# A change to a kernel

A Trainium2 kernel in raw Bass. Each change is traced through the code before it is run; then its result is given, and at the end why.

## The kernel

This version passes the check below. Parts that the changes do not touch are left out, as marked.

~~~python
from contextlib import ExitStack
import concourse.bass as bass
from concourse import mybir
F32 = mybir.dt.float32
F32R = mybir.dt.float32r
BF16 = mybir.dt.bfloat16
ALU = mybir.AluOpType
ACT = mybir.ActivationFunctionType
AX_X = mybir.AxisListType.X
P = 128
B, S, D = 16, 128, 256
DC = D // P
# ... lines 13 to 15 left out
E, I = 16, 176
TOP = 6
NS = 2
NE = E + NS
UC = 2 * I
NW_UP = DC * NE * UC
HCOLS = NE * I
NCH = -(-HCOLS // P)
LAST = HCOLS - (NCH - 1) * P
NW_DN = NCH * D
SL_UP, SL_DN = NW_UP // B, NW_DN // B
NG = -(-NCH // 4)
EPS = 1e-5
MASKED = -1e30
SCRATCH = 7608
PAIRS = HD * HD
TURN_AT = {0: 5, 1: 8, 2: 11, 3: 14, 4: 16}
# ... lines 33 to 40 stand in the diff
def fixed(n):
    return Tile(n, n % 2, n // 2)
def looped(k, off):
    return Tile(k * 2 + off, off % 2, k + off // 2)
def later(t):
    return Tile(t.n + 1, 1 - t.p, t.half + t.p)
def wait(eng, sem, value):
# ... lines 48 to 61 stand in the diff
    out_heads = out.rearrange("b (h i) d -> h b i d", h=HS)
    with ExitStack() as ctx:
        def sb(name, shape, dt=F32):
            return ctx.enter_context(nc.sbuf_tensor(name, shape, dt))
        def bank(name):
            return ctx.enter_context(nc.psum_tensor(name, [P, 512], F32))
        def sem(name):
            return ctx.enter_context(nc.semaphore(name))
# ... lines 70 to 83 left out
        kv_hi = sb("kv_hi", [P, DC, B * PAIRS], F32R)
        kv_lo = sb("kv_lo", [P, DC, B * PAIRS], F32R)
# ... lines 86 to 105 left out
        comb = sb("comb", [P, 2, NE])
        scratch = sb("scratch", [P, SCRATCH])
        at = {"a": 0, "b": 0}
        def carve(stage, cols):
            first = at[stage]
            at[stage] += cols
            assert at[stage] <= SCRATCH
# ... lines 113 to 132 left out
        kv = carve("b", B * PAIRS)
# ... lines 134 to 176 left out
        scores_done = sem("scores_done")
# ... lines 178 to 180 left out
        pT_taken_v = sem("pT_taken_v")
        pT_taken_s = sem("pT_taken_s")
# ... lines 183 to 189 left out
        attn_vec = sem("attn_vec")
        attn_pool = sem("attn_pool")
# ... lines 192 to 194 left out
        q_stats = sem("q_stats")
        q_rstd = sem("q_rstd")
# ... lines 197 to 210 left out
        x3_stats = sem("x3_stats")
        x3_rstd = sem("x3_rstd")
# ... lines 213 to 220 left out
        silu_done = sem("silu_done")
        h_made = sem("h_made")
        h_turned = sem("h_turned")
        hT_hi_ready = sem("hT_hi_ready")
        hT_lo_ready = sem("hT_lo_ready")
        down_read = sem("down_read")
        out_made = sem("out_made")
        out_stored = sem("out_stored")
# ... lines 229 to 235 stand in the diff
        block = ctx.enter_context(nc.Block())
        def all_tiles(eng, tile):
            tile(fixed(0), None, fixed(1), fixed(2))
            with eng.Fori(0, (HS - 4) // 2) as k:
                for o in (1, 2):
                    tile(looped(k, o), looped(k, o - 1), looped(k, o + 1), looped(k, o + 2))
            tile(fixed(HS - 3), fixed(HS - 4), fixed(HS - 2), fixed(HS - 1))
            tile(fixed(HS - 2), fixed(HS - 3), fixed(HS - 1), None)
            tile(fixed(HS - 1), fixed(HS - 2), None, None)
        @block.sync
        def _(sp):
            def load_x(b):
                wait(sp, x_normed, b)
                sp.dma_start(x_in, x[b]).then_inc(x_loaded, 16)
            def load_stage(b):
                wait(sp, weights_split, b * 4)
                sp.dma_start(stage_up, w_up[:, bass.ds(b * SL_UP, SL_UP)]).then_inc(stage_loaded, 16)
                sp.dma_start(stage_dn, w_dn[:, bass.ds(b * SL_DN, SL_DN)]).then_inc(stage_loaded, 16)
            def load_res(b):
                wait(sp, x2_stored, b * 16)
                sp.dma_start(x_res, x[b]).then_inc(xres_loaded, 16)
            def store_x2(b):
                sp.wait_ge(x2_made, b + 1)
                sp.dma_start(x2_dram[bass.ds(b * S, S), :], x_res).then_inc(x2_stored, 16)
            load_x(0)
            sp.dma_start(w_lat, lat_down).then_inc(consts_loaded, 16)
            sp.dma_start(gb[:, :], lat_gb).then_inc(consts_loaded, 16)
            sp.dma_start(w_latup, lat_up).then_inc(consts_loaded, 16)
            sp.dma_start(w_out, w_o).then_inc(consts_loaded, 16)
            sp.dma_start(gw, gate_w).then_inc(consts_loaded, 16)
# ... lines 266 to 274 stand in the diff
                batch(b)
            load_res(B - 2)
            load_stage(B - 1)
            store_x2(B - 2)
            load_res(B - 1)
            store_x2(B - 1)
            sp.wait_ge(x2_stored, 16 * B)
            sp.wait_ge(weights_split, 4 * B)
            def load_x2(t):
                wait(sp, x3_made, t.n)
                sp.dma_start(x2_in, x2_heads[t.n]).then_inc(x2_loaded, 16)
            def load_toep(t):
                wait(sp, toep_lo_ready, t.n)
                sp.dma_start(toep_in, toep[t.n]).then_inc(toep_loaded, 16)
            def load_ctx(t):
                wait(sp, kv_made, t.n * 2)
                sp.dma_start(ctx_in, ctx_t[t.n]).then_inc(ctx_loaded, 16)
# ... lines 292 to 294 left out
            def tile(t, prev, nxt, after):
                if after:
                    load_toep(after)
                if prev:
                    store_out(prev)
                if after:
                    load_x2(after)
                    if not (isinstance(after.n, int) and after.n == HS - 1):
                        load_ctx(later(after))
            load_x2(fixed(0))
# ... lines 305 to 312 stand in the diff
            sp.wait_ge(out_stored, 16 * HS)
        @block.gpsimd
        def _(pool):
            g = nc.gpsimd
            g.memset(half_neg[:, :], -0.5).then_inc(attn_pool, 1)
            g.memset(eps[:, :], EPS).then_inc(attn_pool, 1)
            g.memset(ident[:, :], 0.0).then_inc(attn_pool, 1)
            g.memset(ident_b[:, :], 0.0).then_inc(attn_pool, 1)
            g.memset(causal[:, :], 0.0).then_inc(attn_pool, 1)
            g.memset(comb[:, :, E:NE], 1.0).then_inc(attn_pool, 1)
            g.memset(g_score[:, E:], -1.0).then_inc(attn_pool, 1)
            g.memset(vals[:, :, DH:DH + 1], 1.0).then_inc(attn_pool, 1)
            pool.wait_ge(attn_pool, 8)
            g.affine_select(out=ident[:, :], in_=ident[:, :], compare_op=ALU.not_equal, fill=1.0, base=0,
                            pattern=[[-1, P]], channel_multiplier=1).then_inc(consts_made, 1)
            g.affine_select(out=ident_b[:, :], in_=ident_b[:, :], compare_op=ALU.not_equal, fill=1.0, base=0,
                            pattern=[[-1, P]], channel_multiplier=1).then_inc(consts_made, 1)
            g.affine_select(out=causal[:, :].rearrange("p (h k) -> p h k", h=4),
                            in_=causal[:, :].rearrange("p (h k) -> p h k", h=4), compare_op=ALU.is_ge,
                            fill=MASKED, base=0, pattern=[[0, 4], [-1, P]],
                            channel_multiplier=1).then_inc(consts_made, 1)
            pool.wait_ge(consts_loaded, 16 * 5)
# ... lines 335 to 350 stand in the diff
                up = bass.ds(b * SL_UP, SL_UP)
                g.tensor_copy(wu_hi[:, up], stage_up).then_inc(weights_split, 1)
                pool.wait_ge(weights_split, b * 4 + 1)
                g.tensor_tensor(wu_lo[:, up], stage_up, wu_hi[:, up].bitcast(F32),
                                ALU.subtract).then_inc(weights_split, 1)
            def split_dn(b):
                dn = bass.ds(b * SL_DN, SL_DN)
                g.tensor_copy(wd_hi[:, dn], stage_dn).then_inc(weights_split, 1)
# ... lines 359 to 377 stand in the diff
                    pool.wait_ge(ctx_loaded, t.n * 16 + 16)
                c = ctx_in[:, lc * P:(lc + 1) * P].rearrange("p (b i) -> p b i", b=B)
                shape = [P, B, HD, HD]
                wait(pool, kv_lo_ready, t.n * 2 + lc)
                g.tensor_tensor(kv.rearrange("p (b j i) -> p b j i", b=B, j=HD), c.unsqueeze(3).broadcast_to(shape),
                                c.unsqueeze(2).broadcast_to(shape), ALU.mult).then_inc(kv_made, 1)
            def kv_rest(t, lc):
                pool.wait_ge(kv_hi_ready, t.n * 2 + lc + 1)
# ... lines 386 to 408 stand in the diff
        @block.scalar
        def _(act):
            a = nc.scalar
            def take_xnT(b):
                act.wait_ge(xn_turned, b + 1)
                wait(act, lat_done, b)
                a.copy(xnT, front_b[:, 0:D]).then_inc(xnT_ready, 1)
            def take_latT(b):
                act.wait_ge(lat_turned, b + 1)
                a.activation(latT, front_b[:, 3 * P:4 * P], ACT.Identity, bias=gb[:, 1:2],
# ... lines 419 to 425 stand in the diff
                wait(act, p_turned, b * 4 + r - 1)
                for s in range(4 * r, 4 * r + 4):
# ... lines 428 to 459 stand in the diff
                a.copy(kv_hi[:, lc, :], kv).then_inc(kv_hi_ready, 1)
            def take_qT(t):
                act.wait_ge(q_turned, t.n + 1)
                wait(act, conv_mixed, t.n * 4)
                a.copy(xqT, misc_b[:, 0:D]).then_inc(qT_ready, 1)
            def toep_round(t):
                act.wait_ge(toep_made, t.n + 1)
                wait(act, conv_done, t.n * 4)
                a.copy(t_hi[:, :], toep_in[:, 0:2 * P]).then_inc(toep_hi_ready, 1)
            def x3T_round(t):
                act.wait_ge(x3_turned, t.n + 1)
                a.copy(xT_hi[:, t.p, :, :], misc_b[:, 0:D].rearrange("p (c n) -> p c n", c=DC)).then_inc(xT_hi_ready, 1)
            def gate_exponent(t):
                act.wait_ge(gate_max, t.n + 1)
                a.activation(g_exp[:, :], misc_b[:, D:D + E], ACT.Exp, bias=g_max[:, 0:1]).then_inc(gate_exp, 1)
            def silu(t, e):
                act.wait_ge(up_done, t.n * NE + e + 1)
                a.activation(sil[:, (e % 3) * I:(e % 3 + 1) * I], up_b[e % 3][:, 0:I], ACT.Silu).then_inc(silu_done, 1)
            def h_round(t, grp):
                act.wait_ge(h_turned, t.n * NG + grp + 1)
                wait(act, down_read, t.n * NG + grp)
# ... lines 481 to 483 left out
                       turn_b[0:rows, 0:n * P].rearrange("p (c n) -> p c n", c=n)).then_inc(hT_hi_ready, 1)
            def tile(t, prev, nxt, after):
                for e in range(NE):
                    silu(t, e)
                    for grp, s in TAIL_TURN_AT.items():
                        if prev and s == e:
                            h_round(prev, grp)
# ... lines 491 to 513 stand in the diff
            all_tiles(act, tile)
            h_round(fixed(HS - 1), 5)
            h_round(fixed(HS - 1), 6)
# ... lines 517 to 528 stand in the diff
                wait(dve, xn_turned, b)
                v.tensor_scalar(xn, x_in, mv[:, 0:1], rstd[:, 0:1], ALU.subtract, ALU.mult).then_inc(x_normed, 1)
            def lat_statistics(b):
                dve.wait_ge(lat_done, b + 1)
# ... lines 533 to 539 stand in the diff
                ins.then_inc(lat_stats, 1)
            def norm_lat(b):
                dve.wait_ge(lat_rstd, b + 1)
                wait(dve, lat_turned, b)
                for i in range(2):
                    ins = v.tensor_scalar(lat_n[:, i * LAT:(i + 1) * LAT],
                                          front_b[:, 2 * P + i * LAT:2 * P + (i + 1) * LAT],
                                          mv2[:, i, 0:1], rstd2[:, i:i + 1], ALU.subtract, ALU.mult)
# ... lines 548 to 554 stand in the diff
                v.tensor_copy(vals[:, :, 0:DH],
                              qv_b[:, D:2 * D].rearrange("p (h c) -> p h c", h=H)).then_inc(v_taken, 1)
            def take_pT(b, r):
# ... lines 558 to 601 stand in the diff
                v.bn_aggr(mv[:, :], st[:, 0, :]).then_inc(done, 1)
            def norm_q(t, chain):
                dve.wait_ge(x2_loaded, t.n * 16 + 16)
                statistics(x2_in, q_stats, chain)
                dve.wait_ge(q_rstd, t.n + 1)
                v.tensor_scalar(xq, x2_in, mv[:, 0:1], rstd[:, 0:1], ALU.subtract, ALU.mult).then_inc(q_normed, 1)
            def toep_diag(t):
                w = toep_in
                dve.wait_ge(toep_loaded, t.n * 16 + 16)
                v.scalar_tensor_tensor(out=w[:, 0:P], in0=ident[:, :], scalar=w[:, 2 * P:2 * P + 1], in1=w[:, 0:P],
                                       op0=ALU.mult, op1=ALU.add).then_inc(toep_made, 1)
            def toep_rest(t):
# ... lines 614 to 620 stand in the diff
                dve.wait_ge(conv_done, t.n * 4 + u + 1)
                wait(dve, conv_mixed, t.n * 4 + u)
                shape = [P, B // 2, HD, HD]
                m = mixed.rearrange("p (b j i) -> p b j i", b=B // 2, j=HD)
                q = xqT[:, lc * P + n * 64:lc * P + (n + 1) * 64].rearrange("p (b i) -> p b i", b=B // 2)
                v.tensor_tensor(m, conv_b[u % 2][:, :].rearrange("p (b j i) -> p b j i", b=B // 2, j=HD),
                                q.unsqueeze(2).broadcast_to(shape), ALU.mult).then_inc(conv_taken, 1)
                dve.wait_ge(conv_taken, t.n * 4 + u + 1)
                v.tensor_reduce(conv_o[:, lc * P + n * 64:lc * P + (n + 1) * 64],
                                mixed.rearrange("p (o i) -> p o i", i=HD),
                                AX_X, ALU.add).then_inc(conv_mixed, 1)
            def make_x3(t, chain):
                dve.wait_ge(conv_turned, t.n + 1)
                wait(dve, out_stored, t.n * 16 - 16)
                v.tensor_tensor(x3[t.p], misc_b[:, 0:D], x2_in, ALU.add).then_inc(x3_made, 1)
                dve.wait_ge(x3_made, t.n + 1)
                statistics(x3[t.p], x3_stats, chain)
            def norm_x3(t):
                dve.wait_ge(x3_rstd, t.n + 1)
                v.tensor_scalar(x3n, x3[t.p], mv[:, 0:1], rstd[:, 0:1], ALU.subtract, ALU.mult).then_inc(x3_normed, 1)
# ... lines 641 to 644 left out
            def gating(t, chain):
# ... lines 646 to 648 left out
                chain.link(v.reduce_sum(g_sum[:, 0:1], g_exp[:, :], AX_X))
                chain.link(v.reciprocal(g_sum[:, 1:2], g_sum[:, 0:1]))
                chain.link(v.tensor_scalar(g_score[:, 0:E], g_exp[:, :], g_sum[:, 1:2], None, ALU.mult))
                hold(chain.base)
                chain.link(v.max(g_top[:, :], g_score[:, 0:E]))
                chain.link(v.memset(g_top[:, TOP:8], -1.0))
                hold(chain.base)
                chain.link(v.match_replace(g_rest[:, :], g_top[:, :], g_score[:, :], 0.0))
                chain.link(v.tensor_tensor(g_sel[:, :], g_score[:, 0:E], g_rest[:, 0:E], ALU.subtract))
                chain.link(v.reduce_sum(g_sum[:, 0:1], g_sel[:, :], AX_X))
                chain.link(v.tensor_scalar(g_sum[:, 0:1], g_sum[:, 0:1], 1e-20, None, ALU.add))
                chain.link(v.reciprocal(g_sum[:, 1:2], g_sum[:, 0:1]))
                chain.link(v.tensor_scalar(comb[:, t.p, 0:E], g_sel[:, :], g_sum[:, 1:2], None, ALU.mult))
            def hidden(t, e):
                dve.wait_ge(silu_done, t.n * NE + e + 1)
                grp = (I * (e + 1) - 1) // 512
                wait(dve, h_turned, t.n * NG - NG + grp + 1)
# ... lines 666 to 668 left out
            def h_rest(t, grp):
                dve.wait_ge(hT_hi_ready, t.n * NG + grp + 1)
                n = min(4, NCH - 4 * grp)
                rows = P if grp < NG - 1 else LAST
                v.tensor_tensor(hT_lo[0:rows, 0:n, :], turn_b[0:rows, 0:n * P].rearrange("p (c n) -> p c n", c=n),
                                hT_hi[0:rows, 0:n, :].bitcast(F32), ALU.subtract).then_inc(hT_lo_ready, 1)
            def finish(t):
# ... lines 676 to 684 stand in the diff
                        if prev and s == e:
                            h_rest(prev, grp)
# ... lines 687 to 723 stand in the diff
            finish(fixed(HS - 1))
        @block.tensor
        def _(pe):
            mm = nc.tensor.matmul
            def turn_x(b):
                pe.wait_ge(x_normed, b + 1)
                wait(pe, k_taken, b)
                for c in range(DC):
                    ins = nc.tensor.transpose(front_b[:, c * P:(c + 1) * P], xn[:, c * P:(c + 1) * P], ident[:, :])
                ins.then_inc(xn_turned, 1)
            def latents(b):
                pe.wait_ge(xnT_ready, b + 1)
                for c in range(DC):
                    ins = mm(front_b[:, 2 * P:3 * P], xnT[:, c * P:(c + 1) * P], w_lat[:, c * P:(c + 1) * P],
                             start=(c == 0), stop=(c == DC - 1))
                ins.then_inc(lat_done, 1)
            def turn_lat(b):
                pe.wait_ge(lat_normed, b + 1)
                nc.tensor.transpose(front_b[:, 3 * P:4 * P], lat_n, ident[:, :]).then_inc(lat_turned, 1)
            def keys(b):
                pe.wait_ge(latT_ready, b + 1)
                for v in range(2):
                    for c in range(DC):
                        o = (v * DC + c) * P
                        ins = mm(front_b[:, o:o + P], w_latup[LAT:, D + o:D + o + P], latT[LAT:, :],
                                 start=True, stop=True)
                ins.then_inc(k_done, 1)
            def values(b):
                pe.wait_ge(latT_ready, b + 1)
                wait(pe, q_taken, b)
                wait(pe, v_taken, b)
                mm(qv_b[:, D:2 * D], latT[LAT:2 * LAT, :], w_latup[LAT:2 * LAT, 0:D],
                   start=True, stop=True).then_inc(v_done, 1)
            def queries(b):
                pe.wait_ge(v_done, b + 1)
                for c in range(DC):
# ... lines 760 to 775 stand in the diff
                                     kT[rows, (v * DC + c) * P:(v * DC + c + 1) * P],
                                     start=False, stop=(c == 1 and v == 1), skip_group_check=True)
                ins.then_inc(scores_done, 1)
            def turn_p(b, r):
                pe.wait_ge(exp_done, b * 4 + r + 1)
                for s in range(4):
                    ins = nc.tensor.transpose(score_b[r][:, s * P:(s + 1) * P],
                                              probs[:, (4 * (r % 2) + s) * P:(4 * (r % 2) + s + 1) * P], ident[:, :])
                ins.then_inc(p_turned, 1)
            def weigh(b, r):
                if r == 0:
                    pe.wait_ge(v_taken, b + 1)
                    wait(pe, att_normed, b)
                if r < 3:
                    pe.wait_ge(pT_taken_v, b * 3 + r + 1)
                else:
                    pe.wait_ge(pT_taken_s, b + 1)
                for s in range(4):
                    h = 8 * (s // 2) + 2 * r + s % 2
                    o = h * (DH + 1)
# ... lines 796 to 846 stand in the diff
                mm(out_ap, s_hi, m_lo, start=False, stop=False)
                return mm(out_ap, s_lo, m_hi, start=False, stop=last)
            def turn_q(t):
                pe.wait_ge(q_normed, t.n + 1)
                wait(pe, gate_exp, t.n)
                for c in range(DC):
                    ins = nc.tensor.transpose(misc_b[:, c * P:(c + 1) * P], xq[:, c * P:(c + 1) * P], ident[:, :])
                ins.then_inc(q_turned, 1)
            def conv(t, u):
# ... lines 856 to 859 left out
                wait(pe, conv_taken, t.n * 4 + u - 1)
# ... lines 861 to 866 left out
            def turn_conv(t):
                pe.wait_ge(conv_mixed, t.n * 4 + 4)
                pe.wait_ge(qT_ready, t.n + 1)
                for c in range(DC):
                    ins = nc.tensor.transpose(misc_b[:, c * P:(c + 1) * P], conv_o[:, c * P:(c + 1) * P], ident[:, :])
                ins.then_inc(conv_turned, 1)
# ... lines 873 to 877 left out
            def gate(t):
                pe.wait_ge(xT_lo_ready, t.n + 1)
                for c in range(DC):
                    ins = three(misc_b[:, D:D + E], (xT_hi[:, t.p, c, :], xT_lo[:, t.p, c, :]),
                                (gw_hi[:, c * E:(c + 1) * E], gw_lo[:, c * E:(c + 1) * E]), c == 0, c == DC - 1)
                ins.then_inc(gate_done, 1)
            def up(t, e):
                if e == 0:
                    pe.wait_ge(xT_lo_ready, t.n + 1)
                wait(pe, h_made, t.n * NE + e - 2)
                for c in range(DC):
                    o = (c * NE + e) * UC
# ... lines 890 to 892 left out
            def turn_h(t, grp):
                last_expert = (min(512 * (grp + 1), HCOLS) - 1) // I
                pe.wait_ge(h_made, t.n * NE + last_expert + 1)
                wait(pe, hT_lo_ready, t.n * NG + grp)
# ... lines 897 to 901 left out
            def down(t, grp):
                pe.wait_ge(hT_lo_ready, t.n * NG + grp + 1)
                if grp == 0:
                    wait(pe, out_made, t.n)
# ... lines 906 to 910 left out
                ins.then_inc(down_read, 1)
            def tile(t, prev, nxt, after):
                for e in range(NE):
                    up(t, e)
                    for grp, s in TAIL_DOWN_AT.items():
                        if prev and s == e:
                            down(prev, grp)
# ... lines 918 to 924 stand in the diff
                            turn_h(prev, grp)
                    for grp, s in TURN_AT.items():
                        if s == e:
                            turn_h(t, grp)
# ... lines 929 to 940 stand in the diff
            for u in range(4):
                conv(t0, u)
            turn_conv(t0)
            turn_x3(t0)
            gate(t0)
            pe.wait_ge(weights_split, 4 * B)
            all_tiles(pe, tile)
            end = fixed(HS - 1)
# ... lines 949 to 953 left out
def kernel(x, ctx_2048, L0_attn_W_dq, L0_attn_W_uq, L0_attn_q_ln_g, L0_attn_q_ln_b, L0_attn_W_dkv, L0_attn_W_ukv,
# ... lines 955 to 960 left out
    a = {k: np.asarray(w) for k, w in dict(
        x=x, ctx=ctx_2048, wdq=L0_attn_W_dq, wuq=L0_attn_W_uq, qg=L0_attn_q_ln_g, qb=L0_attn_q_ln_b,
        wdkv=L0_attn_W_dkv, wukv=L0_attn_W_ukv, kg=L0_attn_kv_ln_g, kb=L0_attn_kv_ln_b, wo=L0_attn_W_o,
        taps=L0_xattn_ssm_kernel, skip=L0_xattn_D, gate=L0_ffn_gate_w, w13=L0_ffn_w13, w2=L0_ffn_w2,
# ... lines 965 to 978 left out
    ctx_t = a["ctx"].reshape(B, HS, HD, DC, P).transpose(1, 4, 3, 0, 2).reshape(HS, P, DC * P)
    s13 = a["sw13"].reshape(2, NS, I, D).transpose(1, 0, 2, 3).reshape(NS, UC, D)
    w13 = np.concatenate([a["w13"], s13], axis=0)
    w_up = w13.reshape(NE, UC, DC, P).transpose(3, 2, 0, 1).reshape(P, NW_UP)
    w2 = np.concatenate([a["w2"].transpose(0, 2, 1).reshape(E * I, D), a["sw2"].T,
                         np.zeros((NCH * P - HCOLS, D), f)], axis=0)
    arrays = dict(
        x=a["x"], ctx_t=ctx_t, lat_down=chunked(np.concatenate([a["wdq"], a["wdkv"]], axis=1)),
        lat_gb=np.stack([np.concatenate([a["qg"], a["kg"]]), np.concatenate([a["qb"], a["kb"]])], axis=1),
        lat_up=lat_up, w_o=chunked(a["wo"].T), toep=toep, gate_w=chunked(a["gate"].T), w_up=w_up, w_dn=chunked(w2))
# ... lines 989 to 991 left out
    out = nc.dram_tensor("out_x", (B, S, D), F32, kind="ExternalOutput").ap()
# ... lines 993 to 995 left out
~~~

## The check

Each version is built for the chip and then run in the instruction-level simulator with its race detector on. The run must end, and the outputs must be finite and agree with the reference within bounds. A version can fail by a data race, a semaphore race, a deadlock, NaN or inf, wrong values, a read of memory that it has not written, or a refusal by the build. The simulator fills memory that was never written with NaN and refuses most reads of bytes that still belong to an earlier tile. The race detector takes semaphore waits and drains, with what follows from them, as order. Queue order serves between TensorE's matmuls and transposes, except in the row-tile case below; on another engine it does not order a compute instruction's write after an earlier compute instruction's read, whatever the distance. It also counts as data races, when nothing orders them, two engines on one PSUM bank and 32-partition quadrant, reads included; two matmuls from different row tiles of one tiling mode into one bank and quadrant; and two Pool instructions in which different Q7 cores both read or both write the same 16 partitions, the cores being counted from each operand's start partition. A wait on an engine's compute instruction covers its earlier compute instructions. Most reads of SBUF or PSUM bytes last written under another tensor's name are refused, padding included.

## Change 1, to the kernel above

~~~diff
--- before.py
+++ after.py
@@ -33,8 +33,8 @@
 DOWN_AT = {0: 7, 1: 10, 2: 13, 3: 16}
 TAIL_TURN_AT = {5: 1, 6: 3}
 TAIL_DOWN_AT = {4: 0, 5: 3, 6: 5}
-CONV_AT = {0: 4, 1: 6, 2: 7, 3: 9}
-MIX_AT = {0: 6, 1: 7, 2: 9, 3: 10}
+CONV_AT = {0: 1, 1: 2, 2: 4, 3: 6}
+MIX_AT = {0: 3, 1: 4, 2: 6, 3: 8}
 class Tile:
     def __init__(self, n, p, half):
         self.n, self.p, self.half = n, p, half
@@ -48,14 +48,14 @@
     if not isinstance(value, int) or value > 0:
         eng.wait_ge(sem, value)
 class Chain:
-    def __init__(self, eng, sem, per, n):
-        self.eng, self.sem, self.base, self.per, self.k = eng, sem, n * per, per, 0
+    def __init__(self, eng, sem, base):
+        self.eng, self.sem, self.base, self.k = eng, sem, base, 0
     def link(self, ins):
         ins.then_inc(self.sem, 1)
         self.k += 1
         self.eng.wait_ge(self.sem, self.base + self.k)
-    def close(self):
-        assert self.k == self.per, (self.k, self.per)
+    def close(self, links):
+        assert self.k == links, (self.k, links)
 def build(nc, x, ctx_t, lat_down, lat_gb, lat_up, w_o, toep, gate_w, w_up, w_dn, out):
     x2_dram = nc.dram_tensor("x2_scratch", (B * S, D), F32).ap()
     x2_heads = x2_dram.rearrange("(b h i) d -> h b i d", b=B, h=HS)
@@ -229,7 +229,7 @@
         front_vec = sem("front_vec")
         front_pool = sem("front_pool")
         ATTN_CONSTS = 6
-        FRONT_LINKS = 14
+        FRONT_LINKS = 13
         def hold(value):
             if not isinstance(value, int):
                 nc.vector.memset(held[:, :], 0.0)
@@ -266,9 +266,9 @@
             load_stage(0)
             load_x(1)
             def batch(b):
-                load_res(b)
                 load_x(b + 2)
                 load_stage(b + 1)
+                load_res(b)
                 store_x2(b)
             batch(0)
             with sp.Fori(1, B - 2) as b:
@@ -305,8 +305,8 @@
             load_toep(fixed(0))
             load_ctx(fixed(0))
             load_toep(fixed(1))
+            load_ctx(fixed(1))
             load_x2(fixed(1))
-            load_ctx(fixed(1))
             load_ctx(fixed(2))
             all_tiles(sp, tile)
             store_out(fixed(HS - 1))
@@ -335,16 +335,16 @@
             g.tensor_copy(gw_hi[:, :], gw).then_inc(gw_split, 1)
             pool.wait_ge(gw_split, 1)
             g.tensor_tensor(gw_lo[:, :], gw, gw_hi[:, :].bitcast(F32), ALU.subtract).then_inc(gw_split, 1)
-            def rstd_x(b, k):
+            def rstd_x(b):
                 pool.wait_ge(x_stats, b + 1)
                 g.tensor_tensor(ve[:, 0:1], mv[:, 1:2], eps[:, 0:1], ALU.add).then_inc(attn_pool, 1)
-                pool.wait_ge(attn_pool, k + 1)
+                pool.wait_ge(attn_pool, b * 2 + 9)
                 g.tensor_tensor(rstd[:, 0:1], ve[:, 0:1], half_neg[:, 0:1], ALU.pow).then_inc(x_rstd, 1)
-            def rstd_lat(b, k):
+            def rstd_lat(b):
                 pool.wait_ge(x_rstd, b + 1)
                 pool.wait_ge(lat_stats, b + 1)
                 g.tensor_tensor(ve[:, :], mv2[:, :, 1], eps[:, :], ALU.add).then_inc(attn_pool, 1)
-                pool.wait_ge(attn_pool, k + 2)
+                pool.wait_ge(attn_pool, b * 2 + 10)
                 g.tensor_tensor(rstd2[:, :], ve[:, :], half_neg[:, :], ALU.pow).then_inc(lat_rstd, 1)
             def split_up(b):
                 pool.wait_ge(stage_loaded, b * 32 + 32)
@@ -359,19 +359,22 @@
                 pool.wait_ge(weights_split, b * 4 + 3)
                 g.tensor_tensor(wd_lo[:, dn], stage_dn, wd_hi[:, dn].bitcast(F32),
                                 ALU.subtract).then_inc(weights_split, 1)
-            rstd_x(0, 8)
-            rstd_lat(0, 8)
-            with pool.Fori(0, B - 1) as b:
-                rstd_x(b + 1, b * 2 + 10)
+            rstd_x(0)
+            rstd_lat(0)
+            rstd_x(1)
+            with pool.Fori(0, B - 2) as b:
+                rstd_lat(b + 1)
                 split_up(b)
-                rstd_lat(b + 1, b * 2 + 10)
+                rstd_x(b + 2)
                 split_dn(b)
-            split_up(B - 1)
-            split_dn(B - 1)
-            def rstd_of(t, stats, done, k):
+            rstd_lat(B - 1)
+            for b in (B - 2, B - 1):
+                split_up(b)
+                split_dn(b)
+            def rstd_of(t, stats, done):
                 pool.wait_ge(stats, t.n + 1)
                 g.tensor_tensor(ve[:, 0:1], mv[:, 1:2], eps[:, 0:1], ALU.add).then_inc(front_pool, 1)
-                pool.wait_ge(front_pool, t.n * 2 + k)
+                pool.wait_ge(front_pool, t.n * 2 + (1 if done is q_rstd else 2))
                 g.tensor_tensor(rstd[:, 0:1], ve[:, 0:1], half_neg[:, 0:1], ALU.pow).then_inc(done, 1)
             def make_kv(t, lc):
                 if lc == 0:
@@ -386,23 +389,23 @@
                 g.tensor_tensor(kv_lo[:, lc, :], kv, kv_hi[:, lc, :].bitcast(F32),
                                 ALU.subtract).then_inc(kv_lo_ready, 1)
             def tile(t, prev, nxt, after):
-                if nxt:
-                    rstd_of(nxt, q_stats, q_rstd, 1)
                 if after:
                     make_kv(after, 0)
                     kv_rest(after, 0)
                 if nxt:
-                    rstd_of(nxt, x3_stats, x3_rstd, 2)
+                    rstd_of(nxt, x3_stats, x3_rstd)
                 if after:
                     make_kv(after, 1)
                     kv_rest(after, 1)
-            rstd_of(fixed(0), q_stats, q_rstd, 1)
+                    rstd_of(after, q_stats, q_rstd)
+            rstd_of(fixed(0), q_stats, q_rstd)
             for lc in range(DC):
                 make_kv(fixed(0), lc)
                 kv_rest(fixed(0), lc)
             make_kv(fixed(1), 0)
             kv_rest(fixed(1), 0)
-            rstd_of(fixed(0), x3_stats, x3_rstd, 2)
+            rstd_of(fixed(0), x3_stats, x3_rstd)
+            rstd_of(fixed(1), q_stats, q_rstd)
             make_kv(fixed(1), 1)
             kv_rest(fixed(1), 1)
             all_tiles(pool, tile)
@@ -419,7 +422,7 @@
                              scale=gb[:, 0:1]).then_inc(latT_ready, 1)
             def take_k(b):
                 act.wait_ge(k_done, b + 1)
-                wait(act, scores_done, b)
+                wait(act, scores_done, b * 2)
                 a.copy(kT, front_b[:, :]).then_inc(k_taken, 1)
             def exps(b, r):
                 act.wait_ge(row_max, b * 4 + r + 1)
@@ -428,32 +431,38 @@
                     ins = a.activation(probs[:, (s % 8) * P:(s % 8 + 1) * P], score_b[r][:, (s % 4) * P:(s % 4 + 1) * P],
                                        ACT.Exp, bias=nmax[:, s:s + 1])
                 ins.then_inc(exp_done, 1)
-            def batch(b, nxt):
-                exps(b, 0)
-                if nxt is not None:
-                    take_xnT(nxt)
-                exps(b, 1)
+            def batch(b, n1, n2):
                 exps(b, 2)
+                if n1 is not None:
+                    take_latT(n1)
                 exps(b, 3)
-                if nxt is not None:
-                    take_latT(nxt)
                 act.wait_ge(p_turned, b * 4 + 4)
                 act.wait_ge(weighed, b * 4 + 2)
                 a.copy(probsT[:, 4 * P:8 * P], score_b[3][:, :]).then_inc(pT_taken_s, 1)
-                if nxt is not None:
-                    take_k(nxt)
+                if n1 is not None:
+                    take_k(n1)
                 act.wait_ge(att_turned, b + 1)
                 if isinstance(b, int) and b == 0:
                     act.wait_ge(gw_split, 2)
                 a.copy(attT, proj_b[:, 0:D]).then_inc(attT_ready, 1)
+                if n1 is not None:
+                    exps(n1, 0)
+                if n2 is not None:
+                    take_xnT(n2)
+                if n1 is not None:
+                    exps(n1, 1)
             act.wait_ge(consts_loaded, 16 * 5)
             take_xnT(0)
             take_latT(0)
             take_k(0)
-            batch(0, 1)
-            with act.Fori(1, B - 1) as b:
-                batch(b, b + 1)
-            batch(B - 1, None)
+            take_xnT(1)
+            exps(0, 0)
+            exps(0, 1)
+            batch(0, 1, 2)
+            with act.Fori(1, B - 2) as b:
+                batch(b, b + 1, b + 2)
+            batch(B - 2, B - 1, None)
+            batch(B - 1, None, None)
             def kv_round(t, lc):
                 act.wait_ge(kv_made, t.n * 2 + lc + 1)
                 wait(act, conv_done, t.n * 4)
@@ -491,23 +500,24 @@
                     for grp, s in TURN_AT.items():
                         if s == e:
                             h_round(t, grp)
-                    if nxt and e == 1:
+                    if nxt and e == 0:
                         take_qT(nxt)
-                    if nxt and e == 2:
-                        toep_round(nxt)
+                    if after and e == 7:
+                        kv_round(after, 0)
                     if after and e == 10:
-                        kv_round(after, 0)
-                    if after and e == 16:
+                        toep_round(after)
+                    if nxt and e == 12:
+                        x3T_round(nxt)
+                    if nxt and e == 14:
+                        gate_exponent(nxt)
+                    if after and e == 15:
                         kv_round(after, 1)
-                    if nxt and e == 15:
-                        x3T_round(nxt)
-                    if nxt and e == NE - 1:
-                        gate_exponent(nxt)
             take_qT(fixed(0))
             toep_round(fixed(0))
             kv_round(fixed(0), 0)
             kv_round(fixed(0), 1)
             kv_round(fixed(1), 0)
+            toep_round(fixed(1))
             x3T_round(fixed(0))
             gate_exponent(fixed(0))
             kv_round(fixed(1), 1)
@@ -517,12 +527,10 @@
         @block.vector
         def _(dve):
             v = nc.vector
-            def vec_links(b):
-                return 0 if isinstance(b, int) and b == 0 else b * 3 - 1
             def norm_x(b):
                 dve.wait_ge(x_loaded, b * 16 + 16)
                 v.bn_stats(st[:, 0, :], x_in).then_inc(attn_vec, 1)
-                dve.wait_ge(attn_vec, vec_links(b) + 1)
+                dve.wait_ge(attn_vec, 1 if isinstance(b, int) and b == 0 else b * 3)
                 hold(b)
                 v.bn_aggr(mv[:, :], st[:, 0, :]).then_inc(x_stats, 1)
                 dve.wait_ge(x_rstd, b + 1)
@@ -533,7 +541,7 @@
                 for i in range(2):
                     ins = v.bn_stats(st[:, i, :], front_b[:, 2 * P + i * LAT:2 * P + (i + 1) * LAT])
                 ins.then_inc(attn_vec, 1)
-                dve.wait_ge(attn_vec, vec_links(b) + 2)
+                dve.wait_ge(attn_vec, 2 if isinstance(b, int) and b == 0 else b * 3 + 1)
                 hold(b)
                 for i in range(2):
                     ins = v.bn_aggr(mv2[:, i, :], st[:, i, :])
@@ -548,7 +556,7 @@
                 ins.then_inc(lat_normed, 1)
             def take_q(b):
                 dve.wait_ge(qv_done, b + 1)
-                wait(dve, scores_done, b)
+                wait(dve, scores_done, b * 2)
                 v.tensor_scalar(qT, qv_b[:, 0:D], float(DH) ** -0.5, None, ALU.mult).then_inc(q_taken, 1)
             def take_v(b):
                 wait(dve, weighed, b * 4)
@@ -558,44 +566,50 @@
                 dve.wait_ge(p_turned, b * 4 + r + 1)
                 wait(dve, weighed, b * 4 + r - 1)
                 v.tensor_copy(probsT[:, (r % 2) * 4 * P:(r % 2 + 1) * 4 * P], score_b[r][:, :]).then_inc(pT_taken_v, 1)
-            def batch(b, nxt):
-                if nxt is not None:
-                    norm_x(nxt)
-                dve.wait_ge(scores_done, b + 1)
+            def row_maxima(b):
                 for r in range(4):
+                    dve.wait_ge(scores_done, b * 2 + r // 2 + 1)
                     wait(dve, exp_done, b * 4 + r - 3)
                     v.tensor_reduce(nmax[:, 4 * r:4 * r + 4], score_b[r][:, :].rearrange("p (h k) -> p h k", h=4),
                                     AX_X, ALU.max, negate=True).then_inc(row_max, 1)
+            def batch(b, n1, n2):
+                if n1 is not None:
+                    lat_statistics(n1)
                 take_pT(b, 0)
-                if nxt is not None:
-                    lat_statistics(nxt)
+                if n1 is not None:
+                    norm_lat(n1)
                 take_pT(b, 1)
-                if nxt is not None:
-                    norm_lat(nxt)
                 take_pT(b, 2)
-                if nxt is not None:
-                    take_q(nxt)
+                if n1 is not None:
+                    take_q(n1)
                 dve.wait_ge(weighed, b * 4 + 4)
                 o = pv_b[:, 0:H * (DH + 1)].rearrange("p (h c) -> p h c", h=H)
                 v.reciprocal(rden[:, :], o[:, :, DH]).then_inc(attn_vec, 1)
-                if nxt is not None:
-                    take_v(nxt)
-                dve.wait_ge(attn_vec, b * 3 + 5 if nxt is not None else b * 3 + 3)
+                if n1 is not None:
+                    take_v(n1)
+                dve.wait_ge(attn_vec, b * 3 + 5 if n1 is not None else b * 3 + 3)
                 wait(dve, att_turned, b)
                 v.tensor_tensor(att.rearrange("p (h c) -> p h c", h=H), o[:, :, 0:DH],
                                 rden[:, :].unsqueeze(2).broadcast_to([P, H, DH]), ALU.mult).then_inc(att_normed, 1)
+                if n2 is not None:
+                    norm_x(n2)
+                if n1 is not None:
+                    row_maxima(n1)
                 dve.wait_ge(proj_done, b + 1)
                 dve.wait_ge(xres_loaded, b * 16 + 16)
                 v.tensor_tensor(x_res, proj_b[:, D:2 * D], x_res, ALU.add).then_inc(x2_made, 1)
             norm_x(0)
             lat_statistics(0)
             norm_lat(0)
+            norm_x(1)
             take_q(0)
             take_v(0)
-            batch(0, 1)
-            with dve.Fori(1, B - 1) as b:
-                batch(b, b + 1)
-            batch(B - 1, None)
+            row_maxima(0)
+            batch(0, 1, 2)
+            with dve.Fori(1, B - 2) as b:
+                batch(b, b + 1, b + 2)
+            batch(B - 2, B - 1, None)
+            batch(B - 1, None, None)
             def statistics(src, done, chain):
                 chain.link(v.bn_stats(st[:, 0, :], src))
                 hold(chain.base)
@@ -614,7 +628,7 @@
                 dve.wait_ge(toep_hi_ready, t.n + 1)
                 v.tensor_tensor(t_lo[:, :], toep_in[:, 0:2 * P], t_hi[:, :].bitcast(F32),
                                 ALU.subtract).then_inc(toep_lo_ready, 1)
-            def mix(t, u, chain):
+            def mix(t, u):
                 lc, n = divmod(u, 2)
                 if u == 0:
                     dve.wait_ge(qT_ready, t.n + 1)
@@ -676,9 +690,7 @@
                 dve.wait_ge(down_read, t.n * NG + NG)
                 v.tensor_tensor(x3[t.p], down_b[:, 0:D], x3[t.p], ALU.add).then_inc(out_made, 1)
             def tile(t, prev, nxt, after):
-                chain = Chain(dve, front_vec, FRONT_LINKS - 1, nxt.n) if nxt else None
-                if nxt:
-                    norm_q(nxt, chain)
+                chain = Chain(dve, front_vec, nxt.n * FRONT_LINKS + 1) if nxt else None
                 for e in range(NE):
                     hidden(t, e)
                     for grp, s in TAIL_TURN_AT.items():
@@ -687,37 +699,45 @@
                     for grp, s in TURN_AT.items():
                         if s == e:
                             h_rest(t, grp)
-                    if nxt and e == 0:
-                        toep_diag(nxt)
-                    if nxt and e == 2:
-                        toep_rest(nxt)
                     if prev and e == 6:
                         finish(prev)
                     for u, s in MIX_AT.items():
                         if nxt and s == e:
-                            mix(nxt, u, chain)
+                            mix(nxt, u)
+                    if nxt and e == 9:
+                        make_x3(nxt, chain)
+                    if nxt and e == 10:
+                        norm_x3(nxt)
+                    if after and e == 9:
+                        toep_diag(after)
+                    if after and e == 11:
+                        toep_rest(after)
                     if nxt and e == 12:
-                        make_x3(nxt, chain)
-                    if nxt and e == 13:
-                        norm_x3(nxt)
-                    if nxt and e == 15:
                         x3T_rest(nxt)
-                if nxt:
-                    gating(nxt, chain)
-                    chain.close()
-            chain = Chain(dve, front_vec, FRONT_LINKS - 1, 0)
-            t0 = fixed(0)
+                    if nxt and e == 14:
+                        gating(nxt, chain)
+                    if e == 16 and nxt:
+                        if after:
+                            norm_q(after, chain)
+                        chain.close(FRONT_LINKS if after else FRONT_LINKS - 1)
             dve.wait_ge(consts_made, 3)
+            t0, t1 = fixed(0), fixed(1)
+            chain = Chain(dve, front_vec, 0)
             norm_q(t0, chain)
+            chain.close(1)
             toep_diag(t0)
             toep_rest(t0)
             for u in range(4):
-                mix(t0, u, chain)
+                mix(t0, u)
+            toep_diag(t1)
+            toep_rest(t1)
+            chain = Chain(dve, front_vec, 1)
             make_x3(t0, chain)
             norm_x3(t0)
             x3T_rest(t0)
             gating(t0, chain)
-            chain.close()
+            norm_q(t1, chain)
+            chain.close(FRONT_LINKS)
             all_tiles(dve, tile)
             h_rest(fixed(HS - 1), 5)
             h_rest(fixed(HS - 1), 6)
@@ -760,16 +780,20 @@
                     ins = mm(qv_b[:, c * P:(c + 1) * P], w_latup[0:LAT, c * P:(c + 1) * P], latT[0:LAT, :],
                              start=True, stop=True)
                 ins.then_inc(qv_done, 1)
-            def scores(b):
+            def scores(b, half):
+                banks_now = (2 * half, 2 * half + 1)
                 pe.wait_ge(q_taken, b + 1)
                 pe.wait_ge(k_taken, b + 1)
-                wait(pe, pT_taken_v, b * 3)
-                wait(pe, pT_taken_s, b)
-                for r in range(4):
+                if half == 0:
+                    wait(pe, pT_taken_v, b * 3 - 1)
+                else:
+                    wait(pe, pT_taken_v, b * 3)
+                    wait(pe, pT_taken_s, b)
+                for r in banks_now:
                     mm(score_b[r][:, :], ident_b[:, :], causal[:, :], start=True, stop=False, skip_group_check=True)
                 for c in range(DC):
                     for v in range(2):
-                        for r in range(4):
+                        for r in banks_now:
                             o = (2 * c + v) * P
                             rows = slice(32 * r, 32 * r + 32)
                             ins = mm(score_b[r][:, o:o + P], qT[rows, c * P:(c + 1) * P],
@@ -796,51 +820,59 @@
                     q = (4 * (r % 2) + s) * P
                     ins = mm(pv_b[:, o:o + DH + 1], probsT[:, q:q + P], vals[:, h, :], start=True, stop=True)
                 ins.then_inc(weighed, 1)
-            def project(b):
+            def project_turn(b):
                 pe.wait_ge(att_normed, b + 1)
                 wait(pe, x2_made, b)
                 for c in range(DC):
                     ins = nc.tensor.transpose(proj_b[:, c * P:(c + 1) * P], att[:, c * P:(c + 1) * P], ident[:, :])
                 ins.then_inc(att_turned, 1)
+            def project(b):
                 pe.wait_ge(attT_ready, b + 1)
                 for c in range(DC):
                     ins = mm(proj_b[:, D:2 * D], attT[:, c * P:(c + 1) * P], w_out[:, c * D:(c + 1) * D],
                              start=(c == 0), stop=(c == DC - 1))
                 ins.then_inc(proj_done, 1)
-            def batch(b, nxt):
-                more = nxt is not None
-                scores(b)
-                if more:
-                    turn_x(nxt)
+            def batch(b, n1, n2):
+                if n1 is not None:
+                    latents(n1)
                 turn_p(b, 0)
-                if more:
-                    latents(nxt)
                 turn_p(b, 1)
                 weigh(b, 0)
+                if n1 is not None:
+                    turn_lat(n1)
                 turn_p(b, 2)
-                if more:
-                    turn_lat(nxt)
                 weigh(b, 1)
                 turn_p(b, 3)
-                if more:
-                    values(nxt)
-                    keys(nxt)
-                    queries(nxt)
+                if n1 is not None:
+                    keys(n1)
+                    values(n1)
+                    queries(n1)
                 weigh(b, 2)
                 weigh(b, 3)
+                if n1 is not None:
+                    scores(n1, 0)
+                project_turn(b)
+                if n1 is not None:
+                    scores(n1, 1)
+                if n2 is not None:
+                    turn_x(n2)
                 project(b)
             pe.wait_ge(consts_loaded, 16 * 5)
             pe.wait_ge(consts_made, 3)
             turn_x(0)
             latents(0)
             turn_lat(0)
+            keys(0)
             values(0)
-            keys(0)
             queries(0)
-            batch(0, 1)
-            with pe.Fori(1, B - 1) as b:
-                batch(b, b + 1)
-            batch(B - 1, None)
+            turn_x(1)
+            scores(0, 0)
+            scores(0, 1)
+            batch(0, 1, 2)
+            with pe.Fori(1, B - 2) as b:
+                batch(b, b + 1, b + 2)
+            batch(B - 2, B - 1, None)
+            batch(B - 1, None, None)
             def three(out_ap, stat, mov, first, last):
                 (s_hi, s_lo), (m_hi, m_lo) = stat, mov
                 mm(out_ap, s_hi, m_hi, start=first, stop=False)
@@ -918,7 +950,7 @@
                     for grp, s in DOWN_AT.items():
                         if s == e:
                             down(t, grp)
-                    if nxt and e == 1:
+                    if nxt and e == 0:
                         turn_q(nxt)
                     for grp, s in TAIL_TURN_AT.items():
                         if prev and s == e:
@@ -929,12 +961,12 @@
                     for u, s in CONV_AT.items():
                         if nxt and s == e:
                             conv(nxt, u)
+                    if nxt and e == 9:
+                        turn_conv(nxt)
                     if nxt and e == 12:
-                        turn_conv(nxt)
-                    if nxt and e == 15:
                         turn_x3(nxt)
-                if nxt:
-                    gate(nxt)
+                    if nxt and e == 13:
+                        gate(nxt)
             pe.wait_ge(gw_split, 2)
             t0 = fixed(0)
             turn_q(t0)
~~~

### Trace

1. Hunks in order.
- CONV_AT/MIX_AT: earlier expert slots.
- Chain: explicit base, links checked at close. FRONT_LINKS 14→13.
- SP: load_res after load_x and load_stage; prologue load_ctx(1) before load_x2(1).
- Pool: attn_pool thresholds computed from b; one-batch-deeper pipeline; rstd_of(q) moves to `after`.
- ACT: scores_done doubled; three-batch pipeline; toep_round, kv_round, x3T_round and gate_exponent moved.
- DVE: attn_vec thresholds, row_maxima per half, norm_x two ahead, front work moved.
- PE: scores in halves over score_b[0..1] and [2..3], project split, keys before values, gate at e=13.

2. Is `attn_vec` consistent? DVE order: norm_x(0)→1, lat_statistics(0)→2, norm_x(1)→3 (waits b*3=3). batch(0): lat_statistics(1)→4 (waits 1*3+1), reciprocal→5 (waits 0*3+5), norm_x(2)→6. batch(1): 7, 8, 9. batch(14): no norm_x; lat_statistics(15)→46, reciprocal→47=14*3+5. batch(15): 48=15*3+3. All equal.

3. `attn_pool`: eight memsets, then x(0)→9, lat(0)→10, x(1)→11, lat(1)→12, alternating to lat(15)→40. The thresholds b*2+9 and b*2+10 agree. Can rstd_x(2) overwrite `ve` while rstd_lat(1) reads it? It waits x_stats 3, from norm_x(2), which DVE issues after norm_lat(1) waited lat_rstd 2. Closed. `rstd` and `mv`: bn_aggr follows the attn_vec wait, which covers the earlier tensor_scalar.

4. `scores_done` now rises twice per batch. take_k(b) and take_q(b) wait b*2: both halves of b-1. row_maxima waits b*2+1 for banks 0,1 and b*2+2 for 2,3. Its nmax guard, exp_done 4b+r-3, is exps(b-1,r).

5. Do score halves overwrite transposes still being read? Half 0 of batch b waits pT_taken_v 3b-1, which is r=0 and r=1 of b-1; half 1 waits 3b and pT_taken_s b. Banks 0,1 and 2,3 respectively are free. DVE may read bank 0 while PE writes bank 2: different banks. Within a bank all score matmuls use row tile 32r, with the causal matmul full-height ahead of them.

6. Row tiles: values uses rows 64.. and queries rows 0..63 into qv_b. `pe.wait_ge(v_done, b + 1)` in queries stays, so they are ordered. Keys writes front_b only.

7. front_b: turn_x(b+2) waits k_taken b+2, so ACT has read the keys. take_xnT(b+2) waits lat_done b+2, so latents(b+1) has finished with xnT. Norm and transpose of latents are joined by lat_normed and lat_turned; keys wait latT_ready.

8. Does a steady batch b deadlock? PE latents(b+1) needs take_xnT(b+1), done in ACT batch b-1 between exps(b,0) and exps(b,1); its turn_x needs norm_x(b+1), which DVE runs before row_maxima(b). turn_lat(b+1) needs lat_normed, which DVE issues after take_pT(b,0), already transposed. ACT take_latT precedes exps(b,3), but PE turn_lat precedes turn_p(b,3). k_taken and q_taken come before scores. No cycle.

9. SP against Pool: batch(0) waits weights_split 4 before load_res(0). split_dn(0) follows rstd_x(2), fed by norm_x(2), whose input load_x(2) was issued first, and DVE reaches norm_x(2) before needing x_res. At b=13 load_stage(14) waits 56, behind rstd_x(15), fed by load_x(15). Tail: load_stage(15) waits 60, after rstd_lat(15) and the b=14 splits. Closed.

10. rden: batch(14) has no norm_x. Can reciprocal(15) overwrite rden under the read by batch 14? row_maxima(15) waits scores_done 32; scores(15,1) follows project_turn(14), which waited att_normed 15. Ordered. proj_b: project_turn waits x2_made b, project waits attT_ready; attT's rewrite waits att_turned, issued after the previous project.

11. Chain: old count 13 equals norm_q 1, make_x3 1, and gating's eleven printed links, so lines 646-648 hold none. New: norm_q(t0) takes 1; the base-1 chain takes 1+11+1=13, ending 14. The tile with nxt=1 starts at 1*13+1=14. Without `after` 12 links match FRONT_LINKS-1. front_pool runs q(0)=1, x3(0)=2, q(1)=3: matches 2n+1 and 2n+2.

12. Front prologue cycle? DVE toep_rest(1) needs ACT toep_round(1), which sits behind kv_round(1,0), needing ctx(1). SP now issues load_ctx(1) before load_x2(1), which waits x3_made 1; ctx(1) needs only kv_made 2. norm_q(1) needs load_x2(1), after x3_made 1. Pool rstd_of(1,q) precedes make_kv(1,1); of SP's prologue loads only load_ctx(2) needs kv_made 4. Closed.

13. Tile phase. conv(nxt,3) at e=6 waits conv_taken 4n+2, mixes at e=3 and 4. ACT kv_round(after,0) at e=7 waits conv_done of all four; toep_round(after) at e=10 likewise, so t_hi, and t_lo behind it, are not overwritten early. x3_stats at e=9, norm at 10 (Pool past kv_rest(after,0), ACT e=7), turn_x3 at 12, x3T at 12, gate at 13, gate_max and exponent at 14. norm_q(after) at 16 needs load_x2(after), released by x3_made at e=9, and q_rstd, behind kv_round(after,1) at ACT e=15. Acyclic.

14. make_x3(nxt) writes x3[nxt.p], which is the prev parity; it waits out_stored 16*t, and finish(prev) is at e=6. comb[:, nxt.p] is not the half that hidden(t) reads. xq at e=16: turn_q(nxt) is finished, since mix waited qT_ready. misc_b: turn_q waits gate_exp, turn_conv waits qT_ready. xT_hi[nxt.p]: x3_turned covers the last tile's up. x2_in is reloaded only after make_x3. Lines 873-877 (turn_x3) are left out and unchanged.

15. The riskiest new access is scores(n1, 0) writing banks 0,1 while batch b is still finishing; `wait(pe, pT_taken_v, b * 3 - 1)` closes it. The riskiest new order is the front prologue, closed by load_ctx(1) moving ahead. No fault was found, so the forecast is that the version passes.

Verdict before the run: it passes the check (chance of passing: 86 in 100).

### Result

The version passed the check.

## Why change 1 passed

A near version deadlocked:

~~~text
DeadlockException: Deadlock detected!
simulate(): machine quiescent with 33 timeline(s) still parked — deadlock:
  core 0 I-135: parked on SemWait { wait: SyncWait { sync_type: semaphore, id: 157, ant_name: Some("x3_made"), wait_mode: sem_ge_imm, wait_value: Some(1), wait_reg: None }, receive_overhead_ns: 0 }
  core 0 I-1542: parked on SemWait { wait: SyncWait { sync_type: semaphore, id: 151, ant_name: Some("toep_hi_ready"), wait_mode: sem_ge_imm, wait_value: Some(2), wait_reg: None }, receive_overhead_ns: 7 }
[cut]
~~~

From that version to this one:

~~~diff
--- before.py
+++ after.py
@@ -306,6 +306,6 @@
             load_ctx(fixed(0))
             load_toep(fixed(1))
+            load_ctx(fixed(1))
             load_x2(fixed(1))
-            load_ctx(fixed(1))
             load_ctx(fixed(2))
             all_tiles(sp, tile)
~~~

The version holds most narrowly in the SP prologue, where `load_ctx(fixed(1))` now stands ahead of `load_x2(fixed(1))`. The context load waits only for `kv_made` 2, which both halves of tile 0 supply. The x2 load waits for `x3_made` 1.

In the near version those two lines were swapped. SP stopped in `load_x2(fixed(1))`, which fits the message's `x3_made` wait for 1, so `load_ctx(fixed(1))` was never issued. Pool's `make_kv(fixed(1), 0)` then lacked `ctx_loaded` 32, and ACT's `kv_round(fixed(1), 0)` lacked `kv_made` 3. ACT's `toep_round(fixed(1))` stands behind it, so `toep_hi_ready` stayed at 1. DVE's `toep_rest(t1)` waits for 2, likely I-1542, and `make_x3(t0, chain)`, the only source of `x3_made` 1, comes after it. The ring closes.

The rule comes from the code: a queue parked on a wait does not issue what follows. With the swap, the context for tile 1 arrives first and ACT gets through to the toep round. DVE reaches `make_x3`, and only then is the x2 load released. `load_ctx(fixed(2))` needs `kv_made` 4, which comes after Pool's `rstd_of(fixed(1), q_stats, q_rstd)`, so it stays behind both loads.

The trace in hindsight. The forecast was right. Step 12 decided it: it follows `toep_rest(1)` to `toep_round(1)`, behind `kv_round(1,0)`, to ctx(1), and closes on the moved load. The near version's message shows that same ring. Recounted: `attn_pool` ends at 40, `attn_vec` at 48, gating has eleven printed links, the first chain pair ends at 14, and `load_stage(14)` waits for 56. Step 11 infers that the left-out start of `gating` adds no link, and the passing close checks settle that count. Step 6 takes the latent width as 64 from a left-out constant. Step 14 leans on the left-out lines of `hidden` and `turn_x3`. For the simulator, the run settles these; it proves nothing about the chip.

To carry over. When a prologue takes in a later tile's work on several engines, follow each blocking load on the DMA-issuing queue to the increment that frees it. Check that no load standing behind it on that queue feeds that increment.
